# A change to a kernel

A Trainium2 kernel in Tile for eight cores. Each change is traced through the code before it is run; then its result is given, and at the end why.

## The inputs

From the reference program:

~~~python
kernel_name = 'mk_xattn_ffn_d1_seqx_r8_c3c947'
~~~

The reference program's inputs, by name, type and shape, before any split over the cores:

~~~text
x: bfloat16 [16, 128, 256]
ctx_2048: bfloat16 [16, 128, 256]
L0_xattn_time_decay: bfloat16 [256]
L0_xattn_time_first: bfloat16 [256]
L0_ffn_W1: bfloat16 [1024, 256]
L0_ffn_W2: bfloat16 [256, 1024]
~~~

## The kernel

This version passes the check below.

~~~python
import concourse.bass as bass
from concourse import mybir
from concourse.masks import make_identity
from concourse.replica_groups import CoreAddress, get_dma_mask_from_physical, logical_to_physical_core_id
F32 = mybir.dt.float32
BF = mybir.dt.bfloat16
F16 = mybir.dt.float16
I16 = mybir.dt.int16
A = mybir.AluOpType
AF = mybir.ActivationFunctionType
ARRIVALS = 3 * 16 + 4 * 8
def input_shard_spec():
    return {
        "x": (("core_a", "core_b", "hbm"), None, None),
        "ctx_2048": (("core_a", "core_b", "hbm"), None, None),
    }
def kernel(tc, ins, outs):
    nc = tc.nc
    x, ctx = ins["x"], ins["ctx_2048"]
    td, tf = ins["L0_xattn_time_decay"], ins["L0_xattn_time_first"]
    W1, W2 = ins["L0_ffn_W1"], ins["L0_ffn_W2"]
    out = outs[0]
    B = range(2)
    H = range(2)
    hs = [slice(0, 128), slice(128, 256)]
    fl = "p h t -> p (h t)"
    with tc.sbuf_pool(name="sb", bufs=1) as p, tc.psum_pool(name="ps", bufs=1) as pq:
        def mm(o, l, r, start, stop):
            nc.tensor.matmul(o, l, r, start=start, stop=stop, skip_group_check=True)
        xs = p.tile([128, 2, 256], BF, name="xs")
        cs = p.tile([128, 2, 256], BF, name="cs")
        w1s = p.tile([128, 8, 256], BF, name="w1s")
        w2s = p.tile([128, 2, 1024], BF, name="w2s")
        onesm = p.tile([128, 128], BF, name="onesm")
        eps = p.tile([128, 1], F32, name="eps")
        eps100 = p.tile([128, 1], F32, name="eps100")
        idb = p.tile([128, 128], BF, name="idb")
        idh = p.tile([128, 128], F16, name="idh")
        nidh = p.tile([128, 128], F16, name="nidh")
        cen = p.tile([128, 2, 128], BF, name="cen")
        tdcol = p.tile([128, 2], BF, name="tdcol")
        tfcol = p.tile([128, 2], BF, name="tfcol")
        nmr = p.tile([128, 1], F32, name="nmr")
        tdc = p.tile([128, 2], F32, name="tdc")
        wcol = p.tile([128, 2], F32, name="wcol")
        whi = p.tile([128, 2], BF, name="whi")
        wlo = p.tile([128, 2], BF, name="wlo")
        w0 = p.tile([128, 2, 128], F32, name="w0")
        pp = p.tile([128, 2, 256], F32, name="pp")
        q = p.tile([128, 2, 2, 128], F16, name="q")
        vv = p.tile([128, 2, 2, 129], BF, name="vv")
        xk = p.tile([128, 2, 256], F16, name="xk")
        xcen = p.tile([128, 2, 256], BF, name="xcen")
        f = p.tile([128, 2, 2, 128], F16, name="f")
        d0 = p.tile([128, 2, 2, 128], F32, name="d0")
        st = p.tile([128, 2, 6], F32, name="st")
        mv = p.tile([128, 2, 2], F32, name="mv")
        lnv = p.tile([128, 2], F32, name="lnv")
        rstd = p.tile([128, 2], F32, name="rstd")
        w1t = p.tile([128, 2, 1024], BF, name="w1t")
        w2t = p.tile([128, 8, 256], BF, name="w2t")
        e2 = p.tile([128, 2, 2, 128], F16, name="e2")
        P = p.tile([128, 2, 2, 128], F32, name="P")
        ev = p.tile([128, 2, 2, 128], BF, name="ev")
        S = p.tile([128, 2, 256], BF, name="S")
        T = p.tile([128, 2, 256], F16, name="T")
        lden = p.tile([128, 2, 256], F32, name="lden")
        rden = p.tile([128, 2, 256], F32, name="rden")
        y = p.tile([128, 2, 256], BF, name="y")
        xc = p.tile([128, 2, 2, 128], BF, name="xc")
        sq = p.tile([128, 2, 2, 128], BF, name="sq")
        lv = p.tile([128, 2, 128], F32, name="lv")
        rs10 = p.tile([128, 2, 128], F32, name="rs10")
        qi = p.tile([128, 2, 8, 128], I16, name="qi")
        act = p.tile([128, 2, 8, 128], BF, name="act")
        mine = [p.tile([128, 256], BF, name=f"mine{b}") for b in B]
        every = [p.tile([128, 7, 256], BF, name=f"every{b}") for b in B]
        def bank(i, dtype, shape, name):
            return pq.tile(shape, dtype, name=name, tag=f"bank{i}", bufs=1)
        def wave(n, o):
            for _ in range(n):
                mm(o, onesm[:], onesm[:], True, True)
        with tc.manual_schedule():
            nc.sync.dma_start(out=xs[:, 0, :], in_=x[0, :, :])
            nc.scalar.dma_start(out=tdcol[:], in_=td[:].rearrange("(h c) -> c h", h=2))
            nc.sync.dma_start(out=xs[:, 1, :], in_=x[1, :, :])
            make_identity(nc, idb[:])
            nc.scalar.dma_start(out=tfcol[:], in_=tf[:].rearrange("(h c) -> c h", h=2))
            nc.sync.dma_start(out=cs[:], in_=ctx[:, :, :].rearrange("b t c -> t b c"))
            w1v = W1[:, :].rearrange("(n p) c -> p n c", p=128)
            nc.sync.dma_start(out=w1s[:, 0:4, :], in_=w1v[:, 0:4, :])
            nc.sync.dma_start(out=w1s[:, 4:8, :], in_=w1v[:, 4:8, :])
            nc.sync.dma_start(out=w2s[:], in_=W2[:, :].rearrange("(n p) f -> p n f", p=128))
            nc.scalar.preload_act_table_set("natural_log_exp_and_others")
            nc.vector.memset(onesm[:], 1.0 / 256.0)
            nc.vector.memset(eps[:], 1e-5)
            nc.vector.memset(eps100[:], 1e-7)
            nc.vector.memset(cen[:, 1, :], -1.0 / 256.0)
            nc.vector.memset(vv[:, :, :, 0:1], 0.0)
            nc.vector.memset(f[:, :, :, 0:1], 0.0)
            nc.vector.memset(d0[:, :, :, 0:1], 0.0)
            nc.vector.memset(w0[:, :, 0:1], -1e38)
            kt = [bank(4, F32, [128, 2, 128], "kt0"), bank(5, F32, [128, 2, 128], "kt1")]
            for b in B:
                nc.vector.memset(kt[b][:, :, 0:1], -1e38)
            nc.vector.tensor_copy(idh[:], idb[:])
            nc.vector.tensor_scalar(nidh[:], idb[:], -1.0, None, A.mult)
            nc.gpsimd.tensor_scalar(cen[:, 0, :], idb[:], 1.0 / 256.0, None, A.subtract)
            for b in B:
                nc.gpsimd.memset(every[b][:].bitcast(F32), 0.0)
            warm = bank(2, F32, [128, 512], "warm")
            wave(32, warm[:, 0:128])
            nc.vector.bn_stats(st[:, 0, :], xs[:, 0, :])
            nc.vector.tensor_scalar(tdc[:], tdcol[:], 10.0, None, A.min)
            nc.vector.bn_aggr(mv[:, 0, :], st[:, 0, :])
            nc.scalar.activation(lnv[:, 0:1], mv[:, 0, 1:2], AF.Ln, bias=eps[:])
            nc.scalar.activation(wcol[:], tdc[:], AF.Exp)
            nc.scalar.activation(rstd[:, 0:1], lnv[:, 0:1], AF.Exp, scale=-0.5)
            nc.scalar.activation(
                w0[:, :, 1:128], wcol[:].unsqueeze(2).to_broadcast([128, 2, 127]), AF.Copy, scale=-1.0
            )
            nc.vector.bn_stats(st[:, 1, :], xs[:, 1, :])
            nc.vector.tensor_scalar(whi[:], wcol[:], -1.0, None, A.mult)
            nc.vector.bn_aggr(mv[:, 1, :], st[:, 1, :])
            nc.scalar.activation(lnv[:, 1:2], mv[:, 1, 1:2], AF.Ln, bias=eps[:])
            nc.scalar.activation(rstd[:, 1:2], lnv[:, 1:2], AF.Exp, scale=-0.5)
            nc.vector.tensor_scalar(xk[:, 0, :], xs[:, 0, :], mv[:, 0, 0:1], rstd[:, 0:1], A.subtract, A.mult)
            nc.vector.scalar_tensor_tensor(wlo[:], wcol[:], -1.0, whi[:], A.mult, A.subtract)
            nc.vector.tensor_scalar(nmr[:], mv[:, 1, 0:1], rstd[:, 1:2], -1.0, A.mult, A.mult)
            nc.scalar.activation(xk[:, 1, :], xs[:, 1, :], AF.Identity, bias=nmr[:], scale=rstd[:, 1:2])
            for b in B:
                nc.gpsimd.tensor_scalar(xcen[:, b, :], xs[:, b, :], mv[:, b, 0:1], None, A.subtract)
            a0 = [bank(i, F32, [128, 2, 128], f"a0{b}") for b, i in ((0, 1), (1, 7))]
            ku = [bank(0, F32, [128, 2, 128], "ku0"), bank(6, F32, [128, 2, 128], "ku1")]
            def spread(col):
                return col[:].unsqueeze(2).to_broadcast([128, 2, 128])
            def keys(b):
                for h in H:
                    mm(kt[b][:, h, 1:128], xk[:, b, hs[h]], idh[:, 0:127], h == 0, True)
            def bonus_keys(b):
                for h in H:
                    mm(ku[b][:, h, :], xk[:, b, hs[h]], idh[:], h == 0, True)
                mm(ku[b][:], idb[:], spread(tfcol), False, True)
            xv = bank(3, BF, [128, 2, 2, 128], "xv")
            def decay_pe(b):
                mm(a0[b][:], idb[:], spread(whi), True, False)
                mm(a0[b][:], idb[:], spread(wlo), False, False)
            def w1_pe(g, i):
                wp = bank(i, BF, [128, 2, 512], "wp")
                for h in H:
                    for n in range(4):
                        nc.tensor.transpose(wp[:, h, n * 128 : n * 128 + 128], w1s[:, g * 4 + n, hs[h]], idb[:])
                return wp
            def w2_pe(g, i):
                wp = bank(i, BF, [128, 4, 256], "wp")
                for n in range(4):
                    for h in H:
                        fs = (g * 4 + n) * 128
                        nc.tensor.transpose(wp[:, n, hs[h]], w2s[:, h, fs : fs + 128], idb[:])
                return wp
            def running_max(b):
                nc.vector.tensor_tensor_scan(
                    pp[:, b, :], w0[:].rearrange(fl), kt[b][:].rearrange(fl), -1e38, A.add, A.max
                )
                nc.vector.tensor_tensor(q[:, b].rearrange(fl), ku[b][:].rearrange(fl), pp[:, b, :], A.max)
            def shift_pe(k, b):
                mm(k[b][:, :, 1:128], nidh[:], q[:, b, :, 1:128], False, True)
            def shift_decay_pe(b):
                mm(a0[b][:], nidh[:], q[:, b, :, :], False, False)
                mm(a0[b][:, :, 1:128], idh[:], q[:, b, :, 0:127], False, True)
            def shift_bonus_pe(b):
                mm(ku[b][:], nidh[:], q[:, b, :, :], False, True)
            def exponents_act(b):
                nc.scalar.activation(f[:, b, :, 1:128], kt[b][:, :, 1:128], AF.Exp)
                nc.scalar.activation(d0[:, b, :, 1:128], a0[b][:, :, 1:128], AF.Exp)
                nc.scalar.activation(e2[:, b, :, :], ku[b][:], AF.Exp)
                nc.gpsimd.tensor_tensor(P[:, b, :, :], f[:, b, :, :], vv[:, b, :, 0:128], A.mult)
                nc.gpsimd.tensor_tensor(ev[:, b, :, :], e2[:, b, :, :], vv[:, b, :, 1:129], A.mult)
            def scan(dst, src, b):
                nc.vector.tensor_tensor_scan(
                    dst[:, b, :], d0[:, b].rearrange(fl), src[:, b].rearrange(fl), 0.0, A.mult, A.add
                )
            keys(0)
            bonus_keys(0)
            running_max(0)
            for b in B:
                for h in H:
                    nc.tensor.transpose(xv[:, b, h, :], cs[:, b, hs[h]], idb[:])
            nc.scalar.copy(
                vv[:, :, :, 1:129].rearrange("p b h t -> p (b h) t"), xv[:].rearrange("p b h t -> p (b h) t")
            )
            keys(1)
            decay_pe(0)
            bonus_keys(1)
            shift_pe(kt, 0)
            shift_decay_pe(0)
            shift_bonus_pe(0)
            running_max(1)
            decay_pe(1)
            wa = w1_pe(0, 2)
            exponents_act(0)
            shift_pe(kt, 1)
            shift_decay_pe(1)
            shift_bonus_pe(1)
            wb = w1_pe(1, 3)
            exponents_act(1)
            scan(T, f, 0)
            scan(S, P, 0)
            scan(T, f, 1)
            scan(S, P, 1)
            den = [bank(i, F32, [128, 256], f"den{b}") for b, i in ((0, 4), (1, 5))]
            num = [bank(i, F32, [128, 256], f"num{b}") for b, i in ((0, 0), (1, 1))]
            xcp = [bank(i, F32, [128, 2, 128], f"xcp{b}") for b, i in ((0, 6), (1, 4))]
            def den_pe(b):
                mm(den[b][:], idh[:], e2[:, b].rearrange(fl), True, False)
                mm(den[b][:], idh[:], T[:, b, :], False, True)
            def num_pe(b):
                mm(num[b][:], idb[:], ev[:, b].rearrange(fl), True, False)
                mm(num[b][:], idb[:], S[:, b, :], False, True)
            def recip_ln(b):
                nc.scalar.activation(lden[:, b, :], den[b][:], AF.Ln)
            def recip_exp(b):
                nc.scalar.activation(rden[:, b, :], lden[:, b, :], AF.Exp, scale=-1.0)
            def ydiv(b):
                nc.vector.tensor_tensor(y[:, b, :], num[b][:], rden[:, b, :], A.mult)
            def residual_x(b):
                for h in H:
                    mm(xcp[b][:, h, :], xcen[:, b, hs[h]], idb[:], h == 0, False)
            def centre(b):
                for h in H:
                    mm(xcp[b][:, h, :], cen[:, 0, :], y[:, b, hs[h]], False, False)
                for h in H:
                    mm(xcp[b][:, h, :], cen[:, 1, :], y[:, b, hs[1 - h]], False, True)
            def square(b):
                nc.scalar.activation(sq[:, b], xcp[b][:], AF.Square)
            def evac_xc(b):
                nc.vector.tensor_copy(xc[:, b], xcp[b][:])
            sp = [bank(b, F32, [128, 128], f"sp{b}") for b in B]
            def var_pe(b):
                for h in H:
                    mm(sp[b][:], onesm[:], sq[:, b, h, :], h == 0, h == 1)
            def var_ln(b):
                nc.scalar.activation(lv[:, b, :], sp[b][:], AF.Ln, bias=eps100[:], scale=0.01)
            den_pe(0)
            recip_ln(0)
            nc.scalar.copy(w1t[:, 0, 0:256], wa[:, 0, 0:256])
            recip_exp(0)
            nc.scalar.copy(w1t[:, 0, 256:512], wa[:, 0, 256:512])
            num_pe(0)
            wc = w2_pe(0, 7)
            residual_x(0)
            den_pe(1)
            recip_ln(1)
            recip_exp(1)
            num_pe(1)
            residual_x(1)
            ydiv(0)
            nc.vector.tensor_copy(w1t[:, 1, 0:512], wa[:, 1, :])
            centre(0)
            wd = w2_pe(1, 5)
            ydiv(1)
            centre(1)
            square(0)
            nc.vector.tensor_copy(w1t[:, :, 512:1024], wb[:])
            evac_xc(0)
            square(1)
            evac_xc(1)
            nc.vector.tensor_copy(w2t[:, 0:4, :], wc[:])
            nc.vector.tensor_copy(w2t[:, 4:8, :], wd[:])
            var_pe(0)
            var_ln(0)
            var_pe(1)
            var_ln(1)
            nc.scalar.activation(rs10[:], lv[:], AF.Exp, scale=-0.5)
            nc.scalar.preload_act_table_set("gelu_apprx_tanh_and_others")
            def ffn_in(b, g, i):
                t_ = bank(i, F32, [128, 4, 128], f"hp{b}{g}")
                for n in range(4):
                    fs = slice((g * 4 + n) * 128, (g * 4 + n) * 128 + 128)
                    for h in H:
                        mm(t_[:, n, :], w1t[:, h, fs], xc[:, b, h, :], n + h == 0, h == 1)
                gs = slice(g * 4, g * 4 + 4)
                nc.vector.tensor_tensor(
                    qi[:, b, gs, :], t_[:], rs10[:, b, :].unsqueeze(1).to_broadcast([128, 4, 128]), A.mult
                )
            ffn_in(0, 0, 2)
            ffn_in(0, 1, 3)
            ffn_in(1, 0, 6)
            ffn_in(1, 1, 5)
            op = [bank(i, F32, [128, 256], f"op{b}") for b, i in ((0, 7), (1, 4))]
            for b in B:
                mm(op[b][:], idb[:], xs[:, b, :], True, False)
                for h in H:
                    mm(op[b][:, hs[h]], y[:, b, hs[h]], idb[:], False, False)
            def gelu(b, m0, m1):
                nc.scalar.activation(act[:, b, m0:m1, :], qi[:, b, m0:m1, :], AF.Gelu_apprx_tanh, scale=0.1)
                for m in range(m0, m1):
                    mm(op[b][:], act[:, b, m, :], w2t[:, m, :], False, m == 7)
            gelu(0, 0, 4)
            gelu(0, 4, 8)
            nc.vector.tensor_copy(mine[0][:], op[0][:])
            gelu(1, 0, 4)
            gelu(1, 4, 8)
            nc.vector.tensor_copy(mine[1][:], op[1][:])
        ov = out[:, :, :].rearrange("(r b) t c -> b t r c", b=2)
        with tc.collective(
            replica_groups=[list(range(8))], shared_outs=[every[0][:], every[1][:]], sems=2
        ) as cc:
            for arm in tc.SwitchCoreId([mybir.EngineType.Pool], n=128):
                rank = arm.logical % 8
                root = logical_to_physical_core_id(arm.logical - rank, 0)
                if rank == 0:
                    cc.wait_entry_barrier(synchronizes=[])
                    for b in B:
                        cc.wait_inc(cc.sems[b], ARRIVALS, acquire=[every[b][:]])
                else:
                    to = CoreAddress.from_physical(root)
                    for b in B:
                        cc.remote_dma(
                            every[b][:, rank - 1, :],
                            mine[b][:],
                            remote_sem=cc.sems[b],
                            pid=to.pnc,
                            routing_id=to.rid,
                            dma_engine_mask=get_dma_mask_from_physical(arm.pa.phys, root),
                        )
        for b in B:
            nc.scalar.dma_start(out=ov[b][:, 0, :], in_=mine[b][:])
            nc.sync.dma_start(out=ov[b][:, 1:8, :], in_=every[b][:])
~~~

## The check

Each version is built for the chip and then run in the instruction-level simulator with its race detector on. The run must end, and the outputs must be finite and agree with the reference within bounds. A version can fail by a data race, a semaphore race, a deadlock, NaN or inf, wrong values, a read of memory that it has not written, or a refusal by the build. The simulator fills memory that was never written with NaN and refuses most reads of bytes that still belong to an earlier tile. Tile gives a tile its slot at its first write; tiles of one tag take their slots in the order in which the code first writes them, while other ready work may be reordered; a deadlock over slots is found when the kernel is built.

## Change 1, to the kernel above

~~~diff
--- before.py
+++ after.py
@@ -28,12 +28,8 @@
         def mm(o, l, r, start, stop):
             nc.tensor.matmul(o, l, r, start=start, stop=stop, skip_group_check=True)
         xs = p.tile([128, 2, 256], BF, name="xs")
-        cs = p.tile([128, 2, 256], BF, name="cs")
-        w1s = p.tile([128, 8, 256], BF, name="w1s")
-        w2s = p.tile([128, 2, 1024], BF, name="w2s")
         onesm = p.tile([128, 128], BF, name="onesm")
         eps = p.tile([128, 1], F32, name="eps")
-        eps100 = p.tile([128, 1], F32, name="eps100")
         idb = p.tile([128, 128], BF, name="idb")
         idh = p.tile([128, 128], F16, name="idh")
         nidh = p.tile([128, 128], F16, name="nidh")
@@ -48,7 +44,7 @@
         w0 = p.tile([128, 2, 128], F32, name="w0")
         pp = p.tile([128, 2, 256], F32, name="pp")
         q = p.tile([128, 2, 2, 128], F16, name="q")
-        vv = p.tile([128, 2, 2, 129], BF, name="vv")
+        vv = p.tile([128, 2, 2, 144], BF, name="vv")
         xk = p.tile([128, 2, 256], F16, name="xk")
         xcen = p.tile([128, 2, 256], BF, name="xcen")
         f = p.tile([128, 2, 2, 128], F16, name="f")
@@ -69,7 +65,7 @@
         y = p.tile([128, 2, 256], BF, name="y")
         xc = p.tile([128, 2, 2, 128], BF, name="xc")
         sq = p.tile([128, 2, 2, 128], BF, name="sq")
-        lv = p.tile([128, 2, 128], F32, name="lv")
+        var = p.tile([128, 2, 128], F32, name="var")
         rs10 = p.tile([128, 2, 128], F32, name="rs10")
         qi = p.tile([128, 2, 8, 128], I16, name="qi")
         act = p.tile([128, 2, 8, 128], BF, name="act")
@@ -86,17 +82,15 @@
             nc.sync.dma_start(out=xs[:, 1, :], in_=x[1, :, :])
             make_identity(nc, idb[:])
             nc.scalar.dma_start(out=tfcol[:], in_=tf[:].rearrange("(h c) -> c h", h=2))
-            nc.sync.dma_start(out=cs[:], in_=ctx[:, :, :].rearrange("b t c -> t b c"))
-            w1v = W1[:, :].rearrange("(n p) c -> p n c", p=128)
-            nc.sync.dma_start(out=w1s[:, 0:4, :], in_=w1v[:, 0:4, :])
-            nc.sync.dma_start(out=w1s[:, 4:8, :], in_=w1v[:, 4:8, :])
-            nc.sync.dma_start(out=w2s[:], in_=W2[:, :].rearrange("(n p) f -> p n f", p=128))
+            for b in B:
+                nc.sync.dma_start_transpose(out=vv[:, b, :, 16:144], in_=ctx[b, :, :])
+            nc.sync.dma_start_transpose(out=w1t[:], in_=W1[:, :])
+            nc.sync.dma_start_transpose(out=w2t[:], in_=W2[:, :])
             nc.scalar.preload_act_table_set("natural_log_exp_and_others")
             nc.vector.memset(onesm[:], 1.0 / 256.0)
             nc.vector.memset(eps[:], 1e-5)
-            nc.vector.memset(eps100[:], 1e-7)
             nc.vector.memset(cen[:, 1, :], -1.0 / 256.0)
-            nc.vector.memset(vv[:, :, :, 0:1], 0.0)
+            nc.vector.memset(vv[:, :, :, 15:16], 0.0)
             nc.vector.memset(f[:, :, :, 0:1], 0.0)
             nc.vector.memset(d0[:, :, :, 0:1], 0.0)
             nc.vector.memset(w0[:, :, 0:1], -1e38)
@@ -141,23 +135,9 @@
                 for h in H:
                     mm(ku[b][:, h, :], xk[:, b, hs[h]], idh[:], h == 0, True)
                 mm(ku[b][:], idb[:], spread(tfcol), False, True)
-            xv = bank(3, BF, [128, 2, 2, 128], "xv")
             def decay_pe(b):
                 mm(a0[b][:], idb[:], spread(whi), True, False)
                 mm(a0[b][:], idb[:], spread(wlo), False, False)
-            def w1_pe(g, i):
-                wp = bank(i, BF, [128, 2, 512], "wp")
-                for h in H:
-                    for n in range(4):
-                        nc.tensor.transpose(wp[:, h, n * 128 : n * 128 + 128], w1s[:, g * 4 + n, hs[h]], idb[:])
-                return wp
-            def w2_pe(g, i):
-                wp = bank(i, BF, [128, 4, 256], "wp")
-                for n in range(4):
-                    for h in H:
-                        fs = (g * 4 + n) * 128
-                        nc.tensor.transpose(wp[:, n, hs[h]], w2s[:, h, fs : fs + 128], idb[:])
-                return wp
             def running_max(b):
                 nc.vector.tensor_tensor_scan(
                     pp[:, b, :], w0[:].rearrange(fl), kt[b][:].rearrange(fl), -1e38, A.add, A.max
@@ -174,8 +154,8 @@
                 nc.scalar.activation(f[:, b, :, 1:128], kt[b][:, :, 1:128], AF.Exp)
                 nc.scalar.activation(d0[:, b, :, 1:128], a0[b][:, :, 1:128], AF.Exp)
                 nc.scalar.activation(e2[:, b, :, :], ku[b][:], AF.Exp)
-                nc.gpsimd.tensor_tensor(P[:, b, :, :], f[:, b, :, :], vv[:, b, :, 0:128], A.mult)
-                nc.gpsimd.tensor_tensor(ev[:, b, :, :], e2[:, b, :, :], vv[:, b, :, 1:129], A.mult)
+                nc.gpsimd.tensor_tensor(P[:, b, :, :], f[:, b, :, :], vv[:, b, :, 15:143], A.mult)
+                nc.gpsimd.tensor_tensor(ev[:, b, :, :], e2[:, b, :, :], vv[:, b, :, 16:144], A.mult)
             def scan(dst, src, b):
                 nc.vector.tensor_tensor_scan(
                     dst[:, b, :], d0[:, b].rearrange(fl), src[:, b].rearrange(fl), 0.0, A.mult, A.add
@@ -183,12 +163,6 @@
             keys(0)
             bonus_keys(0)
             running_max(0)
-            for b in B:
-                for h in H:
-                    nc.tensor.transpose(xv[:, b, h, :], cs[:, b, hs[h]], idb[:])
-            nc.scalar.copy(
-                vv[:, :, :, 1:129].rearrange("p b h t -> p (b h) t"), xv[:].rearrange("p b h t -> p (b h) t")
-            )
             keys(1)
             decay_pe(0)
             bonus_keys(1)
@@ -197,12 +171,10 @@
             shift_bonus_pe(0)
             running_max(1)
             decay_pe(1)
-            wa = w1_pe(0, 2)
             exponents_act(0)
             shift_pe(kt, 1)
             shift_decay_pe(1)
             shift_bonus_pe(1)
-            wb = w1_pe(1, 3)
             exponents_act(1)
             scan(T, f, 0)
             scan(S, P, 0)
@@ -232,22 +204,17 @@
                 for h in H:
                     mm(xcp[b][:, h, :], cen[:, 1, :], y[:, b, hs[1 - h]], False, True)
             def square(b):
-                nc.scalar.activation(sq[:, b], xcp[b][:], AF.Square)
-            def evac_xc(b):
-                nc.vector.tensor_copy(xc[:, b], xcp[b][:])
+                nc.scalar.activation(sq[:, b], xcp[b][:], AF.Square, scale=0.1)
             sp = [bank(b, F32, [128, 128], f"sp{b}") for b in B]
             def var_pe(b):
                 for h in H:
                     mm(sp[b][:], onesm[:], sq[:, b, h, :], h == 0, h == 1)
-            def var_ln(b):
-                nc.scalar.activation(lv[:, b, :], sp[b][:], AF.Ln, bias=eps100[:], scale=0.01)
+            def rs10_pool(b):
+                nc.gpsimd.tensor_scalar(rs10[:, b, :], var[:, b, :], 1e-7, -0.5, A.add, A.pow)
             den_pe(0)
             recip_ln(0)
-            nc.scalar.copy(w1t[:, 0, 0:256], wa[:, 0, 0:256])
             recip_exp(0)
-            nc.scalar.copy(w1t[:, 0, 256:512], wa[:, 0, 256:512])
             num_pe(0)
-            wc = w2_pe(0, 7)
             residual_x(0)
             den_pe(1)
             recip_ln(1)
@@ -255,24 +222,20 @@
             num_pe(1)
             residual_x(1)
             ydiv(0)
-            nc.vector.tensor_copy(w1t[:, 1, 0:512], wa[:, 1, :])
+            ydiv(1)
             centre(0)
-            wd = w2_pe(1, 5)
-            ydiv(1)
+            square(0)
+            nc.scalar.copy(xc[:, 0], xcp[0][:])
+            var_pe(0)
+            nc.vector.tensor_copy(var[:, 0, :], sp[0][:])
+            rs10_pool(0)
             centre(1)
-            square(0)
-            nc.vector.tensor_copy(w1t[:, :, 512:1024], wb[:])
-            evac_xc(0)
             square(1)
-            evac_xc(1)
-            nc.vector.tensor_copy(w2t[:, 0:4, :], wc[:])
-            nc.vector.tensor_copy(w2t[:, 4:8, :], wd[:])
-            var_pe(0)
-            var_ln(0)
+            nc.scalar.preload_act_table_set("gelu_apprx_tanh_and_others")
+            nc.vector.tensor_copy(xc[:, 1], xcp[1][:])
             var_pe(1)
-            var_ln(1)
-            nc.scalar.activation(rs10[:], lv[:], AF.Exp, scale=-0.5)
-            nc.scalar.preload_act_table_set("gelu_apprx_tanh_and_others")
+            nc.vector.tensor_copy(var[:, 1, :], sp[1][:])
+            rs10_pool(1)
             def ffn_in(b, g, i):
                 t_ = bank(i, F32, [128, 4, 128], f"hp{b}{g}")
                 for n in range(4):
~~~

### Trace

1. Hunks in order.
- Tiles `cs`, `w1s`, `w2s` and `eps100` are removed.
- `vv` grows from 129 to 144 in its last axis, and `lv` is replaced by `var` (same shape and dtype).
- The loads of `ctx`, `W1` and `W2` become four `nc.sync.dma_start_transpose` calls into `vv[:, b, :, 16:144]`, `w1t` and `w2t`. The `eps100` memset goes, and the zero column moves to `vv[:, :, :, 15:16]`.
- `xv` (bank 3), `w1_pe`, `w2_pe` and their calls (banks 2, 3, 7, 5) and evacuations go.
- `P` and `ev` read `vv` at 15:143 and 16:144.
- `square` gains `scale=0.1`. `var_ln` and the Exp are replaced by a PSUM copy into `var` plus `rs10_pool` on GpSimd.
- The tail is reordered: `xc[:, 0]` is evacuated by ScalarE, and the gelu table preload moves before the second variance.

2. Removed names. Could anything still name `cs`, `w1s`, `w2s`, `eps100`, `lv`, `xv`, `wa`, `wb`, `wc`, `wd` or `evac_xc`? Their users were the transposes, `var_ln`, the copies and the final Exp, all deleted by the same diff. `w1t` and `w2t` are created with the other tiles, before the DMA lines. No dangling name remains.

3. Legality of the transposing DMA. The Trainium skill, on DMA, requires a HWDGE queue, an SBUF destination, a 2-byte dtype, partitions a multiple of 16, and 32-byte alignment. The queue is `nc.sync`. The earlier plain HWDGE loads put the same DRAM tensors into BF tiles, and a cast on that queue is not allowed, so the sources are 2-byte. The destination has 128 partitions. In `vv` a row of 144 is 288 bytes = 9·32, the `b` stride is 576 = 18·32, and the start column 16 is byte 32. So the four blocks start at 32, 320, 608 and 896, all multiples of 32. `w1t` blocks step 2048 bytes and `w2t` blocks 512 bytes. Tile bases are padded in 32-byte units. Alignment holds.

4. Do the shapes and index maps agree? `ctx[b]` is [128 t, 256 c]; its transpose is 256 by 128, laid as [128, 2, 128] with c = h·128 + p. The old path wrote `xv[:, b, h, :]` from `cs[:, b, hs[h]]`, the same map. For `W1` (1024 by 256), the old result was `w1t[p, h, f]` = W1[f, h·128+p]; the new out is [128, 2, 1024]. For `W2` (256 by 1024), the old `w2t[p, n, c]` = W2[c, n·128+p]; the new out is [128, 8, 256]. All three follow one rule: the transposed row index splits as (block, partition). Element counts are 32768, 262144 and 262144 on both sides. How the call folds 256 or 1024 rows into blocks is not printed; the block-major reading is the natural one, and some risk stays here.

5. Transposes in flight together. The skill's DMA page warns that two transposing streams silently corrupt each other. All four are on SP, one stream. The ScalarE queue carries plain loads and a table preload only. Closed by `nc.sync` on each of the four lines.

6. Transposes beside remote writes. The skill's hang page names a cycle of cores or SEngines in which receivers and senders transpose while remote writes are in flight. Ranks 1 to 7 send `mine[b]`, which depends on `op`, thus on `w2t`, `w1t` and, through `y`, on `vv`. So each sender's four transposes have landed before its first data write. Rank 0 sends no data; at most its readiness signals go out early. A cycle would need a return write from a core still transposing, and none exists. Tile also serializes transposes against remote-DMA sends.

7. `vv` contents. Reads by `P` start at 15: t = 0 meets column 15, zeroed by the memset; t = 64 meets column 79 = v[63]; t = 127 meets column 142 = v[126]. `ev` at t = 0 meets column 16 = v[0], and at t = 127 column 143 = v[127]. Columns 0:15 are never written; does any read touch them? The only readers are the two GpSimd multiplies, with lowest column 15. No unwritten byte is read, and memset and DMA bytes (30–31 against 32 on) do not overlap.

8. Slots by tag, in order of first write.
- bank0: ku0, num0, sp0.
- bank1: a00, num1, sp1.
- bank2: warm, hp00.
- bank3: hp01 alone.
- bank4: kt0, den0, xcp1, op1.
- bank5: kt1, den1, hp11.
- bank6: ku1, xcp0, hp10.
- bank7: a01, op0.

Could a wait close into a cycle? sp0 is first written by `var_pe(0)` and needs `ydiv(0)`, the reader of num0, which stands earlier. sp1 needs `ydiv(1)`, now before `centre(0)`. xcp1 needs `recip_ln(0)`, which is earlier. hp10 on bank 6 needs `square(0)` and the ScalarE copy of xcp0, both earlier. op1 on bank 4 needs `square(1)` and the VectorE copy of xcp1, both earlier. Every dependency points backwards in the code, so no engine waits on later work in its own stream.

9. Engine order in the tail. TensorE: centre(0), var_pe(0), centre(1), var_pe(1). ScalarE: square(0), copy xc0, square(1), preload. VectorE: ydiv(0), ydiv(1), var0 copy, xc1 copy, var1 copy. GpSimd: rs10 for 0, then 1. `var_pe(0)` waits for `square(0)`, which waits for `centre(0)`: no loop. ScalarE and VectorE both read xcp1 in bank 4; a collision is a hardware error by the skill's PSUM page, but Tile serializes two engines on one bank of a tensor.

10. Accumulation. `residual_x` starts with `h == 0`, and `centre` adds with start False; between them bank 6 or bank 4 gets no other start. `sp` starts at h == 0 and ends at h == 1. Banks 0 and 1 are distinct. Unchanged in effect.

11. New GpSimd operands. `var` and `rs10` are SBUF fp32, so GpSimd's lack of PSUM access is respected by the VectorE copy of `sp[b]` into `var`. Is `A.pow` accepted on that engine? The Trainium skill does not say which ALU ops GpSimd takes, and no printed line shows a refusal. `var` is written for each `b` before `rs10_pool(b)`. GpSimd's own cross-core hazard does not arise: `rs10` is read by VectorE in `ffn_in`.

12. Arithmetic. Old: Ln(0.01·m + 1e-7), then Exp(-0.5·). New: squares of 0.1·x average to 0.01·m, then (… + 1e-7)^-0.5. The same number, scale 10·rstd. The base is at least 1e-7, so no inf or NaN. `qi` and the gelu scale 0.1 are untouched.

13. Tables. Ln and Exp all precede `square(1)`; only Gelu follows the moved preload. The scalar copy of xc0 stands before it.

14. Space. Removing `cs`, `w1s` and `w2s` frees 1 + 4 + 4 KiB per partition; `vv` grows by 120 bytes.

15. Weighing. No ordering, slot, content or arithmetic fault was found. The riskiest new access is the transposing write into `vv[:, b, :, 16:144]`, closed by the 144 row and 16 start (32-byte multiples) and by the reads at 15:143 and 16:144. Residual doubt is over builder acceptance of the blocked 3-D outputs and of `pow` on GpSimd. The forecast is a pass.

Verdict before the run: it passes the check (chance of passing: 82 in 100).

### Result

The version was refused by the build.

~~~text
AssertionError: tensor_scalar on nc.gpsimd: op0=add and op1=pow must each be one of bypass, add, subtract, mult, max, min, is_equal, is_gt, is_ge, is_le, is_lt, the Pool engine's TENSOR_SCALAR op set (neuron-cc: NCC_IXCG966 "Instruction engine check failed (Pool)"; a bit-vector op pair is a Vector-engine-only form there, NCC_IBIR766). not_equal and the bit-vector ops run on nc.vector.tensor_scalar; divide, pow, mod and abs_max on neither engine's tensor_scalar
~~~

## Trying a fix

The message names a tensor_scalar on nc.gpsimd with op0=add and op1=pow. One line has that pair: rs10_pool's `nc.gpsimd.tensor_scalar(rs10[:, b, :], var[:, b, :], 1e-7, -0.5, A.add, A.pow)`, which the change put in place of the Ln and Exp. The list allows add but not pow. It also bars pow from VectorE's tensor_scalar, so moving the line does not help. Steps 11 and 15 doubted pow without settling it. A repair has to supply (var + 1e-7)^-0.5 from accepted operations. GpSimd can keep the add, and ScalarE can do Ln, then Exp at scale -0.5, needing no `eps100`. The change moved the gelu preload ahead of rs10_pool(1), so it must follow the last Exp again. No other printed line uses pow.

~~~diff
--- before.py
+++ after.py
@@ -211,5 +211,7 @@
                     mm(sp[b][:], onesm[:], sq[:, b, h, :], h == 0, h == 1)
             def rs10_pool(b):
-                nc.gpsimd.tensor_scalar(rs10[:, b, :], var[:, b, :], 1e-7, -0.5, A.add, A.pow)
+                nc.gpsimd.tensor_scalar(rs10[:, b, :], var[:, b, :], 1e-7, None, A.add)
+                nc.scalar.activation(var[:, b, :], rs10[:, b, :], AF.Ln)
+                nc.scalar.activation(rs10[:, b, :], var[:, b, :], AF.Exp, scale=-0.5)
             den_pe(0)
             recip_ln(0)
@@ -232,9 +234,9 @@
             centre(1)
             square(1)
-            nc.scalar.preload_act_table_set("gelu_apprx_tanh_and_others")
             nc.vector.tensor_copy(xc[:, 1], xcp[1][:])
             var_pe(1)
             nc.vector.tensor_copy(var[:, 1, :], sp[1][:])
             rs10_pool(1)
+            nc.scalar.preload_act_table_set("gelu_apprx_tanh_and_others")
             def ffn_in(b, g, i):
                 t_ = bank(i, F32, [128, 4, 128], f"hp{b}{g}")
~~~

No pow remains, and the single add with None matches forms the kernel already builds. Ln and Exp give (var + 1e-7)^-0.5 from a positive base, before the gelu preload. ScalarE's Ln for 0 waits on var_pe(0), which needs only the earlier square(0), so no loop forms. No tile is added. The refusal came after the transposing DMA calls had been traced, so those calls were accepted; their block order and later stages stay the main risk. Chance of passing: 80 in 100.

The patched version passed the check.

The run bears the cause out: with `pow` gone the build and the check pass, though not on a chip. This cures the fault. Given up are the power off ScalarE and the early gelu preload; no run tested that preload's move alone. "needs only the earlier square(0)" is false: `sp0` also waits on bank 0 for `ydiv(0)`, likewise earlier. Alternatively, Ln could read `sp[b]` with `eps100` restored as bias.

## Why change 1 failed

The deciding rule is the builder's and comes from its message: it judges both ops of a GpSimd `tensor_scalar` as the instruction is made. The first call to reach the line is `rs10_pool(0)`; shapes, memory and ordering play no part. Before the change these lines were safe because ScalarE took the inverse root through `AF.Ln` with `bias=eps100[:]` and `AF.Exp`, and no ALU power was asked of any engine.

On a chip. The build refuses this version, so no program exists and nothing reaches a chip.

The trace in hindsight. Step 11 reached the right line and asked the right question: "Is `A.pow` accepted on that engine?" It then let the question go because "no printed line shows a refusal", which closes a step on the absence of a rule. Step 15 kept `pow` as residual doubt and named the transposing write the riskiest access.

The printed kernel gave grounds for weighting it more. Its own GpSimd `tensor_scalar` calls use only `A.subtract`, and its VectorE ones only `A.min`, `A.mult` and `A.subtract`. It never uses `pow`. The exact set is a rule of the builder that the message prints.

Step 5 miscounts: the four transposing calls stand on three lines, one of them in a loop over `b`. It also says that the ScalarE queue carries only plain loads and a table preload, but the plain stores of `mine[b]` are issued there too. Its conclusion, one SP stream, stands. The doubts about the folded transposes in step 4 did not bear out: the patched version passes with those DMAs unchanged.

To carry over. When a change gives a GpSimd `tensor_scalar` a new ALU op, check both `op0` and `op1` against the Pool engine's set; `pow` is in neither GpSimd's nor VectorE's `tensor_scalar`, and an inverse square root can be built from an add, `AF.Ln` and `AF.Exp`.
